# A change to a kernel

A Trainium2 kernel in raw Bass. Each change is traced through the code before it is run; then its result is given, and at the end why.

## The inputs

The reference program's inputs, by name, type and shape:

~~~text
x: float32 [8, 112, 256]
ctx_1024: float32 [8, 375, 256]
mask_SxS2_ik0: int32 [112, 375]
L0_attn_w_qkv: float32 [256, 768]
L0_attn_b_qkv: float32 [768]
L0_attn_w_out: float32 [256, 256]
L0_attn_b_out: float32 [256]
L0_xattn_Wq: float32 [256, 256]
L0_xattn_Wk: float32 [256, 256]
L0_xattn_Wv: float32 [256, 256]
L0_ffn_W1: float32 [1024, 256]
L0_ffn_b1: float32 [1024]
L0_ffn_W2: float32 [256, 1024]
L0_ffn_b2: float32 [256]
~~~

## The kernel

This version passes the check below. Parts that the changes do not touch are left out, as marked.

~~~python
from contextlib import ExitStack
import concourse.bass as bass
from concourse import mybir
ALU = mybir.AluOpType
ACT = mybir.ActivationFunctionType
AX = mybir.AxisListType
F32 = mybir.dt.float32
F32R = mybir.dt.float32r
BF16 = mybir.dt.bfloat16
I32 = mybir.dt.int32
B, S, D = 8, 112, 256
T = B * S
P = 128
KD = D // P
NH, DH = 16, 16
S2 = 375
CC, CP = 3, 125
F = 1024
FB = F // P
TC = 256
HALVES = 2
HB = B // HALVES
HT = HB * S
NG, GH = 4, 4
QUAD = 32
WARM, WARM_GAP = 30, 6
EDGE = S - 1 - 64
MAGIC = 0x5F3759DF
STRIDE, WINDOW = 32, 64
EPS = 1e-5
BIG = -1.0e30
PARTS = 3
QK = 6 * DH
QKM = QK + 2
Q_RUNS = [(0, 0, 3), (3, 0, 2), (5, 0, 1)]
K_RUNS = [(0, 0, 3), (3, 1, 2), (5, 2, 1)]
def build(nc, x, ctx_rows, ctx_cols, mask, w_qkv, b_qk, b_v, w_out, b_out, wq, wk, wv_t,
          w1_t, b1, w2_t, b2, eye, eye_b, k_ones, band, band_t, out):
    with ExitStack() as stack:
        def sb(name, shape, dt=F32, where=stack):
            return where.enter_context(nc.sbuf_tensor(name, shape, dt))
        def bank(name):
            return stack.enter_context(nc.psum_tensor(name, [P, 512], F32))
        def sem(name):
            return stack.enter_context(nc.semaphore(name))
# ... lines 46 to 60 left out
        eye_s = sb("eye_s", [P, P])
# ... lines 62 to 73 left out
        stats = sb("stats", [S, 3, B, 6])
# ... lines 75 to 79 left out
        nmax = sb("nmax", [S, NH])
        shift = sb("shift", [NH, 2, S], BF16)
# ... lines 82 to 124 left out
        parts_d = nc.dram_tensor("parts_d", (2, PARTS, P, 2, T), BF16, kind="Internal").ap()
        banks = [bank(f"bank{i}") for i in range(8)]
        def sems(names):
            return [sem(n) for n in names.split()]
# ... lines 129 to 133 left out
        st_ok, mv_ok, var_ok, root_ok, xn_ok = sems("st_ok mv_ok var_ok root_ok xn_ok")
# ... lines 135 to 139 left out
        wa_p, wa_ok, ws_ok, wsp_ok, thr_sum, thr_mean, thr_ok, low_ok, tern_ok = sems(
            "wa_p wa_ok ws_ok wsp_ok thr_sum thr_mean thr_ok low_ok tern_ok")
        s_ok, max_ok, mt_ok, sh_ok, sl_ok, shift_ld = sems("s_ok max_ok mt_ok sh_ok sl_ok shift_ld")
        wal_ok, woh_ok, wol_ok, otl_ok, xtl_ok, ytl_ok = sems("wal_ok woh_ok wol_ok otl_ok xtl_ok ytl_ok")
        st_p, exp_ok, pv_ok, ov_ok, op_ok, rec_ok, o_ok, otp_ok, ot_ok, ao_ok, x1_ok = sems(
            "st_p exp_ok pv_ok ov_ok op_ok rec_ok o_ok otp_ok ot_ok ao_ok x1_ok")
# ... lines 146 to 152 left out
        def by_vector(h, f):
            return h == 1 and f % 2 == 1
        def after(eng, signal, count):
            if count > 0:
                eng.wait_ge(signal, count)
        V0, OV, OP, SMALL, AO = 4, 4, 5, 6, 7
        XT, TT, SC, YY, PT, CO = 0, 0, 1, 2, 3, 5
        HID = (6, 7)
        OUT = (4, 0, 1, 3)
        block = stack.enter_context(nc.Block())
        @block.sync
        def _(sp):
# ... lines 165 to 192 left out
            def parts_to_dram(n):
                h, m = n // 4, n % 4
                sp.wait_ge(p3_ok, n + 1)
                sp.dma_start(parts_d[m // 2, :, :, m % 2, HT * h:HT * h + HT].rearrange("c p t -> p c t"),
                             part_s[:, m]).then_inc(pw_ok[m], 16)
# ... lines 198 to 204 left out
            for b in range(B):
                sp.wait_ge(sl_ok, b + 1)
                for r in range(2):
                    sp.dma_start(q_st[QK + r:QK + r + 1, :, S * b:S * b + S],
                                 shift[:, r, :]).then_inc(shift_ld, 16)
                for side, i in (((0, 0),), ((0, 1), (0, 2), (1, 0)), ((1, 1), (1, 2)))[b] if b < 3 else ():
                    stack_parts(1, side, i)
# ... lines 212 to 216 left out
        def _(pool):
            def ternary(i):
# ... lines 219 to 222 left out
                for c in range(KD * F // TC):
# ... lines 224 to 228 left out
                    pool.wait_ge(low_ok, 2 * n + 2)
                    pool.tensor_tensor(tf[:, sl], wf[:, sl], low_s[:, c % 2, :], ALU.subtract).then_inc(tern_ok, 1)
            pool.memset(warm_s, 0.0).then_inc(warm_ok, 1)
            pool.dma_start(eye_s[:], eye).then_inc(ld_eye, 16)
            for c in range(5):
                cols = slice(P * c, P * c + P) if c < 4 else slice(2 * D, 3 * D)
                pool.wait_ge(wh_ok, c + 1)
                pool.tensor_tensor(wl_s[:, :, cols], wqkv_s[:, :, cols], wh_s[:, :, cols].bitcast(F32),
                                   ALU.subtract).then_inc(wl_ok, 1)
            for n in range(8):
                pool.wait_ge(p2_ok, n + 1)
                pool.tensor_tensor(part_s[:, n % 4, 2, :], rest_s[:, n % 2, :], part_s[:, n % 4, 1, :],
                                   ALU.subtract).then_inc(p3_ok, 1)
                if n == 0:
                    pool.memset(ones_s[:], 1.0).then_inc(ones_ok, 1)
                    pool.memset(v_s[:, :, :, DH:DH + 1], 1.0).then_inc(vones_ok, 1)
            pool.wait_ge(woh_ok, 1)
            pool.tensor_tensor(wout_l[:], wout_s[:], wout_h[:].bitcast(F32), ALU.subtract).then_inc(wol_ok, 1)
            pool.wait_ge(ld_c, 16 * 7)
            pool.wait_ge(xn_ok, B)
# ... lines 249 to 251 left out
            pool.wait_ge(xnp_ok, 2 * KD)
            pool.tensor_tensor(wvt_l[:], wvt_s[:], wvt_h[:].bitcast(F32), ALU.subtract).then_inc(wol_ok, 1)
            def ctx_cols_load(c):
                cols = slice(2 * S2 * c, 2 * S2 * (c + 1))
                pool.dma_start(ctx_t[:, :, cols], ctx_cols[:, cols].rearrange("(k p) t -> p k t", p=P)).then_inc(ld_ctxt[c], 16)
            def ctx_rows_load(c):
                rows = slice(2 * CC * c, 2 * CC * (c + 1))
                pool.dma_start(ctx_r[:, rows, :],
                               ctx_rows.rearrange("(c p) d -> p c d", p=CP)[:, rows, :]).then_inc(ld_ctxr[c], 16)
# ... lines 261 to 271 left out
            for c in range(HB):
# ... lines 273 to 275 left out
                ctx_rows_load(c)
            pool.wait_ge(thr_sum, 1)
            pool.tensor_scalar(thr[:, 0, :], thr[:, 0, :], 1.0 / (F * D), 1e-8, ALU.mult, ALU.max).then_inc(thr_mean, 1)
            pool.wait_ge(thr_mean, 1)
# ... lines 280 to 287 left out
        def _(act):
            def wide(n, at=0):
                return banks[n][:, at:at + KD * S].rearrange("p (k s) -> p k s", k=KD)
            def rows_out(h):
                for k in range(KD):
                    act.wait_ge(xnp_ok, KD * h + k + 1)
                    act.copy(xnh_t[:, k, HT * h:HT * h + HT], banks[k][:, 0:HT]).then_inc(xnt_ok, 1)
            def first_part(n):
                act.wait_ge(qkp_ok, n + 1)
                after(act, pw_ok[n % 4], 16 * (n // 4))
                act.activation(part_s[:, n % 4, 0, :], banks[2 + n % 2][:, 0:HT], ACT.Identity,
                               bias=bqk_s[:, n % 4:n % 4 + 1]).then_inc(p1_ok, 1)
            def second_part(n):
                act.wait_ge(r1_ok, n + 1)
                act.copy(part_s[:, n % 4, 1, :], rest_s[:, n % 2, :]).then_inc(p2_ok, 1)
            for c in range(5):
                cols = slice(P * c, P * c + P) if c < 4 else slice(2 * D, 3 * D)
                act.wait_ge(*((ld_qk, 32) if c < 4 else (ld_v, 32)))
                act.copy(wh_s[:, :, cols], wqkv_s[:, :, cols]).then_inc(wh_ok, 1)
            rows_out(0)
            first_part(0)
# ... lines 309 to 318 left out
            for m in range(KD):
                act.wait_ge(wa_p, m + 1)
                act.copy(wa_h[:, m, :], banks[m][:, 0:D]).then_inc(wa_ok, 1)
            act.copy(wout_h[:], wout_s[:]).then_inc(woh_ok, 1)
            def shift_high(b):
                act.wait_ge(mt_ok, b + 1)
                after(act, shift_ld, 32 * b)
                act.copy(shift[:, 0, :], banks[SMALL][0:NH, 0:S]).then_inc(sh_ok, 1)
            def values_out(b):
                act.wait_ge(pv_ok, NG * b + NG)
                after(act, op_ok, b)
                act.copy(ov_s[:], banks[OV][:, 0:NG * S].rearrange("p (g s) -> p g s", g=NG)).then_inc(ov_ok, 1)
            def probs(b, g):
                n = NG * b + g
                act.wait_ge(st_p, n + 1)
                after(act, pv_ok, n - 1)
                act.activation(pt_s[:, g % 2, :, :],
                               banks[2 + g % 2][0:S, 0:GH * S].rearrange("p (h s) -> p h s", h=GH),
                               ACT.Exp, scale=DH ** -0.5).then_inc(exp_ok, 1)
            def heads_out(b):
                act.wait_ge(otp_ok, b + 1)
                after(act, ao_ok, b)
                act.copy(ot_h[:], wide(SMALL)).then_inc(ot_ok, 1)
            def a_slot(b):
                if 0 <= b - 1 < B:
                    shift_high(b - 1)
                if 0 <= b - 3 < B:
                    values_out(b - 3)
                if 0 <= b - 2 < B:
                    probs(b - 2, 0)
                    probs(b - 2, 1)
                if 0 <= b - 3 < B:
                    heads_out(b - 3)
                if b == 3:
                    act.wait_ge(wol_ok, 1)
                    act.copy(wvt_h[:], wvt_s[:]).then_inc(woh_ok, 1)
                if 0 <= b - 2 < B:
                    probs(b - 2, 2)
                    probs(b - 2, 3)
            def norm_out(b):
                act.wait_ge(xtp_ok, b + 1)
                after(act, ttp_ok, b)
                act.copy(xt_h[:], wide(XT)).then_inc(xt_ok, 1)
            def query_out(b):
                act.wait_ge(ttp_ok, b + 1)
                after(act, s2_ok, b)
                act.copy(tt_s[:], wide(TT, KD * S)).then_inc(tt_ok, 1)
            def cross_probs(b):
                act.wait_ge(nm2_ok, b + 1)
                after(act, ptp_ok, b)
                after(act, r2_ok, b)
                act.activation(p2_s[:], sc_s[:], ACT.Exp, bias=red_s[:, 0:1],
                               accum_out=red_s[:, 1:2]).then_inc(e2_ok, 1)
            def probs_out(b):
                act.wait_ge(ptp_ok, b + 1)
                after(act, yp_ok, b)
                act.copy(p2t_s[:], banks[PT][0:CP, 0:CC * S].rearrange("p (c s) -> p c s", c=CC)).then_inc(pt_ok, 1)
            def context_out(b):
                act.wait_ge(yp_ok, b + 1)
                after(act, co_ok, b)
                act.copy(yt_h[:], wide(YY)).then_inc(yt_ok, 1)
            def x_slot(b):
                if 0 <= b - 1 < B:
                    probs_out(b - 1)
                if b + 1 < B:
                    norm_out(b + 1)
                if b < B:
                    cross_probs(b)
                if 0 <= b - 1 < B:
                    context_out(b - 1)
                if b + 1 < B:
                    query_out(b + 1)
            def ffn_in(h):
                for k in range(KD):
                    act.wait_ge(x3p_ok, KD * h + k + 1)
                    act.copy(xh_t[:, k, HT * h:HT * h + HT], banks[HID[k]][:, 0:HT]).then_inc(x3h_ok, 1)
            def ffn_hidden(h, f):
                n = FB * h + f
                act.wait_ge(hp_ok, n + 1)
                after(act, hl_ok, n - 3)
                act.activation(h_s[:, n % 4, :], banks[HID[n % 2]][:, 0:HT], ACT.Gelu,
                               bias=b1_s[:, f:f + 1]).then_inc(h_ok, 1)
                if not by_vector(h, f):
                    act.wait_ge(h_ok, n + 1)
                    act.copy(hh_s[:, f, HT * h:HT * h + HT], h_s[:, n % 4, :]).then_inc(hh_ok, 1)
            for b in range(B):
                a_slot(b)
            shift_high(B - 1)
            values_out(B - 3)
            probs(B - 2, 0)
            probs(B - 2, 1)
            norm_out(0)
            heads_out(B - 3)
            probs(B - 2, 2)
            probs(B - 2, 3)
            query_out(0)
            values_out(B - 2)
            probs(B - 1, 0)
            probs(B - 1, 1)
            cross_probs(0)
            norm_out(1)
            heads_out(B - 2)
            probs(B - 1, 2)
            query_out(1)
            probs(B - 1, 3)
            values_out(B - 1)
            probs_out(0)
            norm_out(2)
            cross_probs(1)
            heads_out(B - 1)
            context_out(0)
            query_out(2)
            for b in range(2, B - 1):
                x_slot(b)
            act.wait_ge(ld_c, 16 * 7)
            ffn_in(0)
            probs_out(B - 2)
            context_out(B - 2)
            cross_probs(B - 1)
            act.wait_ge(s2_ok, B)
            ffn_hidden(0, 0)
            ffn_hidden(0, 1)
            probs_out(B - 1)
            ffn_hidden(0, 2)
            context_out(B - 1)
            for f in range(3, FB):
                ffn_hidden(0, f)
# ... lines 446 to 449 left out
        def _(dve):
            def row_stats(n, b):
                dve.bn_stats(stats[:, n, b, :], (x_s if n == 0 else x1_s)[:, b, :]).then_inc(st_ok, 1)
            def root_guess(n, h):
                cols = slice(HB * h, HB * h + HB)
                call = HALVES * n + h
                dve.wait_ge(st_ok, HB * (call + 1))
                for b in range(HB * h, HB * h + HB):
                    dve.bn_aggr(mv[:, n, b, :], stats[:, n, b, :]).then_inc(mv_ok, 1)
                dve.wait_ge(mv_ok, HB * (call + 1))
                v = var[:, n, cols]
                dve.tensor_scalar(v, mv[:, n, cols, 1], EPS, None, ALU.add).then_inc(var_ok, 1)
                dve.wait_ge(var_ok, call + 1)
                dve.tensor_scalar(root[:, n, 0, cols].bitcast(I32), v.bitcast(I32), -0.5, float(MAGIC),
                                  ALU.mult, ALU.add).then_inc(root_ok, 1)
            def newton_step(n, h, i):
                cols = slice(HB * h, HB * h + HB)
                v, y, done = var[:, n, cols], root[:, n, i, cols], 10 * (HALVES * n + h) + 3 * i
                dve.wait_ge(root_ok, done + 1)
                dve.tensor_tensor(tmp[:, 0, cols], y, y, ALU.mult).then_inc(root_ok, 1)
                dve.wait_ge(root_ok, done + 2)
                dve.scalar_tensor_tensor(tmp[:, 1, cols], tmp[:, 0, cols], -0.5, v,
                                         ALU.mult, ALU.mult).then_inc(root_ok, 1)
                dve.wait_ge(root_ok, done + 3)
                dve.scalar_tensor_tensor(root[:, n, i + 1, cols], tmp[:, 1, cols], 1.5, y,
                                         ALU.add, ALU.mult).then_inc(root_ok, 1)
            def inverse_root(n, h):
                root_guess(n, h)
                for i in range(3):
                    newton_step(n, h, i)
                dve.wait_ge(root_ok, 10 * (HALVES * n + h + 1))
            def normalize(dst, n, b, signal):
                dve.tensor_scalar(dst, (x_s if n == 0 else x1_s)[:, b, :], mv[:, n, b, 0:1], root[:, n, 3, b:b + 1],
                                  ALU.subtract, ALU.mult).then_inc(signal, 1)
            def remainder(n):
                dve.wait_ge(p1_ok, n + 1)
                after(dve, p3_ok, n - 1)
                dve.scalar_tensor_tensor(rest_s[:, n % 2, :], banks[2 + n % 2][:, 0:HT], bqk_s[:, n % 4:n % 4 + 1],
                                         part_s[:, n % 4, 0, :], ALU.add, ALU.subtract).then_inc(r1_ok, 1)
            def rows_low(h):
                for k in range(KD):
                    dve.wait_ge(xnt_ok, KD * h + k + 1)
                    dve.tensor_tensor(xnl_t[:, k, HT * h:HT * h + HT], banks[k][:, 0:HT],
                                      xnh_t[:, k, HT * h:HT * h + HT].bitcast(F32), ALU.subtract).then_inc(xnl_ok, 1)
            def add_value_bias(b):
                dve.wait_ge(ld_v, 32)
                dve.wait_ge(vp_ok, b + 1)
                dve.tensor_tensor(v_s[:, b, :, 0:DH],
                                  banks[V0 + b % 4][0:S, 0:D].rearrange("p (h d) -> p h d", h=NH),
                                  bv_s[:].rearrange("p (h d) -> p h d", h=NH), ALU.add).then_inc(v_ok, 1)
            dve.wait_ge(ld_x[0], 16)
            for b in range(HB):
# ... lines 502 to 529 left out
            for b in range(HB, B):
                add_value_bias(b)
            def weight_sum(i, k):
                dve.wait_ge(ld_w[i], 32)
                n = KD * F // 4
                w = (w1_s, w2_s)[i]
                dve.tensor_reduce(wsum[:, i, k:k + 1], w[:].rearrange("p a b -> p (a b)")[:, n * k:n * k + n],
                                  AX.X, ALU.add, apply_absolute_value=True).then_inc(ws_ok, 1)
            def weight_totals():
                dve.wait_ge(wsp_ok, 1)
                dve.tensor_reduce(thr[:, 0, :], banks[AO][:, 0:8].rearrange("p (i k) -> p i k", k=4),
                                  AX.X, ALU.add).then_inc(thr_sum, 1)
            def low_part(low, high, bank_n, done, n, signal):
                dve.wait_ge(done, n + 1)
                dve.tensor_tensor(low[:], banks[bank_n][:, 0:KD * S].rearrange("p (k s) -> p k s", k=KD),
                                  high[:].bitcast(F32), ALU.subtract).then_inc(signal, 1)
            def query_key_weights_low():
                for m in range(KD):
                    dve.wait_ge(wa_ok, m + 1)
                    dve.tensor_tensor(wa_l[:, m, :], banks[m][:, 0:D], wa_h[:, m, :].bitcast(F32),
                                      ALU.subtract).then_inc(wal_ok, 1)
            def clear_values_bank():
                dve.wait_ge(v_ok, B)
                dve.memset(banks[OV][:, 0:NG * S], 0.0).then_inc(ovz_ok, 1)
            def cross_mask():
                dve.wait_ge(ld_c, 16 * 7)
                dve.tensor_scalar(mask_s, mask_i[:], 0.0, BIG, ALU.is_equal, ALU.mult).then_inc(mask_ok, 1)
            def shift_low(b):
                dve.wait_ge(sh_ok, b + 1)
                dve.tensor_tensor(shift[:, 1, :], banks[SMALL][0:NH, 0:S], shift[:, 0, :], ALU.subtract).then_inc(sl_ok, 1)
            def row_max(b, g):
                dve.wait_ge(s_ok, NG * b + g + 1)
                if g == 0:
                    after(dve, mt_ok, b)
                dve.tensor_reduce(nmax[:, GH * g:GH * g + GH],
                                  banks[g % 2][0:S, 0:GH * S].rearrange("p (h s) -> p h s", h=GH),
                                  AX.X, ALU.max, negate=True).then_inc(max_ok, 1)
            def divide(b):
                dve.wait_ge(op_ok, b + 1)
                after(dve, otp_ok, b)
                o = banks[OP][0:S, :].rearrange("p (h d) -> p h d", d=QUAD)
                dve.reciprocal(rec_s[:], o[:, :, DH]).then_inc(rec_ok, 1)
                dve.wait_ge(rec_ok, b + 1)
                dve.tensor_tensor(o_s[:].rearrange("p (h d) -> p h d", h=NH), o[:, :, 0:DH],
                                  rec_s[:].unsqueeze(2).to_broadcast([S, NH, DH]), ALU.mult).then_inc(o_ok, 1)
            def heads_low(b):
                after(dve, ao_ok, b)
                low_part(ot_l, ot_h, SMALL, ot_ok, b, otl_ok)
            def norm_low(b):
                after(dve, ttp_ok, b)
                low_part(xt_l, xt_h, XT, xt_ok, b, xtl_ok)
            def context_low(b):
                after(dve, co_ok, b)
                low_part(yt_l, yt_h, YY, yt_ok, b, ytl_ok)
            def residual(b):
                dve.wait_ge(ao_ok, b + 1)
                dve.wait_ge(xb_ok, b + 1)
                dve.tensor_tensor(x1_s[:, b, :], banks[AO][0:S, 0:D], x_s[:, b, :], ALU.add).then_inc(x1_ok, 1)
                dve.wait_ge(x1_ok, b + 1)
                row_stats(1, b)
            def a_slot(b):
                if 0 <= b - 1 < B:
                    shift_low(b - 1)
                if b < B:
                    row_max(b, 0)
                if 0 <= b - 3 < B:
                    divide(b - 3)
                if b < B:
                    for g in range(1, NG):
                        row_max(b, g)
                        if b == 1 and g == 1:
                            clear_values_bank()
                        if 0 <= b - 3 and g == 2:
                            heads_low(b - 3)
                        if 4 <= b < 7 and 3 * (b - 4) + g - 1 < 8:
                            weight_sum((3 * (b - 4) + g - 1) // 4, (3 * (b - 4) + g - 1) % 4)
                        if b == B - 1:
                            if g == 1:
                                root_guess(1, 0)
                            newton_step(1, 0, g - 1)
                            if g == 2:
                                weight_totals()
                if 0 <= b - 3 < B:
                    residual(b - 3)
            def norm_rows(b):
                after(dve, xtp_ok, b)
                normalize(xr_s[:], 1, b, xr_ok)
            def cross_max(b):
                dve.wait_ge(s2_ok, b + 1)
                after(dve, e2_ok, b)
                dve.scalar_tensor_tensor(sc_s[:], banks[SC][0:S, 0:S2], D ** -0.5, mask_s,
                                         ALU.mult, ALU.add).then_inc(sc_ok, 1)
                dve.wait_ge(sc_ok, b + 1)
                dve.tensor_reduce(red_s[:, 0:1], sc_s[:], AX.X, ALU.max, negate=True).then_inc(nm2_ok, 1)
            def cross_reciprocal(b):
                dve.wait_ge(e2_ok, b + 1)
                after(dve, x2_ok, b - 1)
                dve.reciprocal(rec2_s[:, b % 2:b % 2 + 1], red_s[:, 1:2]).then_inc(r2_ok, 1)
            def cross_residual(b):
                dve.wait_ge(co_ok, b + 1)
                dve.wait_ge(r2_ok, b + 1)
                dve.scalar_tensor_tensor(x1_s[:, b, :], banks[CO][0:S, 0:D], rec2_s[:, b % 2:b % 2 + 1],
                                         x1_s[:, b, :], ALU.mult, ALU.add).then_inc(x2_ok, 1)
                dve.wait_ge(x2_ok, b + 1)
                row_stats(2, b)
            def ffn_norm(b):
                dve.wait_ge(root_ok, 10 * (2 * HALVES + b // HB + 1))
                normalize(xn_s[:, b, :], 2, b, xn_ok)
            def ffn_in(h):
                for k in range(KD):
                    dve.wait_ge(x3h_ok, KD * h + k + 1)
                    dve.tensor_tensor(xl_t[:, k, HT * h:HT * h + HT], banks[HID[k]][:, 0:HT],
                                      xh_t[:, k, HT * h:HT * h + HT].bitcast(F32), ALU.subtract).then_inc(x3l_ok, 1)
            def ffn_hidden(h, f):
                n = FB * h + f
# ... lines 645 to 649 left out
                else:
                    dve.wait_ge(hh_ok, f + 1 if h == 0 else FB + f // 2 + 1)
                dve.tensor_tensor(hl_s[:, f, toks], h_s[:, n % 4, :], hh_s[:, f, toks].bitcast(F32),
                                  ALU.subtract).then_inc(hl_ok, 1)
            def ffn_out(b):
                dve.wait_ge(f_ok, b + 1)
                dve.wait_ge(xb2_ok, b + 1)
                dve.tensor_tensor(x_s[:, b, :], banks[OUT[b % 4]][0:S, 0:D], x_s[:, b, :], ALU.add).then_inc(y2_ok, 1)
            query_key_weights_low()
            for b in range(B):
                a_slot(b)
            dve.wait_ge(root_ok, 10 * (HALVES + 1))
            norm_rows(0)
            shift_low(B - 1)
            divide(B - 3)
            cross_mask()
            norm_low(0)
            norm_rows(1)
            heads_low(B - 3)
            residual(B - 3)
            divide(B - 2)
            cross_max(0)
            cross_reciprocal(0)
            norm_low(1)
            norm_rows(2)
            heads_low(B - 2)
            residual(B - 2)
            divide(B - 1)
            cross_max(1)
            norm_low(2)
            norm_rows(3)
            heads_low(B - 1)
            cross_reciprocal(1)
            context_low(0)
            residual(B - 1)
            cross_residual(0)
            root_guess(1, 1)
            cross_max(2)
            norm_low(3)
            newton_step(1, 1, 0)
            cross_reciprocal(2)
            newton_step(1, 1, 1)
            context_low(1)
            cross_residual(1)
            newton_step(1, 1, 2)
            dve.wait_ge(root_ok, 10 * 2 * HALVES)
            norm_rows(4)
            for b in (3, 4):
                cross_max(b)
                norm_low(b + 1)
                norm_rows(b + 2)
                cross_reciprocal(b)
                context_low(b - 1)
                cross_residual(b - 1)
            cross_max(5)
            norm_low(6)
            root_guess(2, 0)
            norm_rows(7)
            newton_step(2, 0, 0)
            cross_reciprocal(5)
            newton_step(2, 0, 1)
            context_low(4)
            cross_residual(4)
            newton_step(2, 0, 2)
            dve.wait_ge(xnp_ok, 4)
            cross_max(6)
            norm_low(7)
            ffn_norm(0)
            cross_reciprocal(6)
            ffn_norm(1)
            context_low(5)
            ffn_norm(2)
            ffn_norm(3)
            cross_residual(5)
            ffn_in(0)
            cross_max(7)
            context_low(6)
            cross_reciprocal(7)
            cross_residual(6)
            for f in range(2):
                ffn_hidden(0, f)
            context_low(7)
            cross_residual(7)
            root_guess(2, 1)
            for f in range(2, 5):
                ffn_hidden(0, f)
                newton_step(2, 1, f - 2)
            for f in range(5, FB):
                ffn_norm(f - 1)
# ... lines 739 to 751 left out
        def _(pe):
            def rows_to_columns(h, first, signal, to=(0, 1)):
                for k in range(KD):
                    for i in range(HB):
                        pe.wait_ge(xn_ok, first + HB * h + i + 1)
                        if first == 0:
                            after(pe, xnl_ok, KD * h)
                        mm = pe.transpose(banks[to[k]][:, S * i:S * i + S],
                                          xn_s[:, HB * h + i, P * k:P * k + P], eye_s[0:S, 0:S])
                    mm.then_inc(signal, 1)
            def split_over_k(out, lhs, rhs):
                for k in range(KD):
                    mm = pe.matmul(out, lhs(k), rhs(k), start=(k == 0), stop=(k == KD - 1))
                return mm
            def exact_product(out, left, right, late, late_low=None):
                products = ((0, 0), (1, 0), (0, 1)) if late == "right" else ((0, 0), (0, 1), (1, 0))
                for i, (a, b) in enumerate(products):
                    if i == 2 and late_low:
                        pe.wait_ge(*late_low)
                    for k in range(KD):
                        mm = pe.matmul(out, left[a](k), right[b](k), start=(i == 0 and k == 0),
                                       stop=(i == 2 and k == KD - 1))
                return mm
            def both(high, low, a, b):
                return [lambda k: high[:, k, a:b], lambda k: low[:, k, a:b]]
            def query_key_block(n):
                h, m = n // 4, n % 4
                after(pe, r1_ok, n - 1)
                pe.wait_ge(wh_ok, m + 1)
                pe.wait_ge(wl_ok, m + 1)
                exact_product(banks[2 + n % 2][:, 0:HT], both(wh_s, wl_s, P * m, P * m + P),
                              both(xnh_t, xnl_t, HT * h, HT * h + HT), "right",
                              (xnl_ok, KD * (h + 1))).then_inc(qkp_ok, 1)
            def value_rows(b):
                after(pe, v_ok, b - 3)
                pe.wait_ge(wh_ok, 5)
                pe.wait_ge(wl_ok, 5)
                exact_product(banks[V0 + b % 4][0:S, 0:D], both(xnh_t, xnl_t, S * b, S * b + S),
                              both(wh_s, wl_s, 2 * D, 3 * D), "left",
                              (xnl_ok, KD * (b // HB + 1))).then_inc(vp_ok, 1)
            def keep_warm(count):
                for _ in range(count):
                    pe.matmul(banks[AO][:, 0:HT], warm_s[:, 0:P], warm_s, start=True, stop=True)
# ... lines 795 to 811 left out
            def query_key_weights(m):
                split_over_k(banks[m][:, 0:D], lambda k: wq_s[:, k, P * m:P * m + P],
                             lambda k: wk_s[:, k, :]).then_inc(wa_p, 1)
# ... lines 815 to 830 left out
            def scores(b, g):
                after(pe, max_ok, NG * b + g - 1)
                masked_scores(g % 2, band_s, q_st, k_st, slice(S * b, S * b + S), g, QK, s_ok)
            def scores_t(b, g):
                if g == 0:
                    pe.wait_ge(shift_ld, 32 * (b + 1))
                after(pe, exp_ok, NG * b + g - 1)
                masked_scores(2 + g % 2, bandt_s, k_st, q_st, slice(S * b, S * b + S), g, QKM, st_p)
            def values(b, g):
                pe.wait_ge(exp_ok, NG * b + g + 1)
                if g == 0:
                    after(pe, ov_ok, b)
                for i in range(GH):
                    mm = pe.matmul(banks[OV][QUAD * i:QUAD * i + DH + 1, S * g:S * g + S], v_s[:, b, GH * g + i, :],
                                   pt_s[:, g % 2, i, :], start=True, stop=True)
                mm.then_inc(pv_ok, 1)
            def values_to_rows(b):
                pe.wait_ge(ov_ok, b + 1)
                after(pe, o_ok, b)
                for g in range(NG):
                    mm = pe.transpose(banks[OP][0:S, P * g:P * g + P], ov_s[:, g, :], eye_s[:])
                mm.then_inc(op_ok, 1)
            def heads_to_columns(b):
                pe.wait_ge(o_ok, b + 1)
                pe.wait_ge(sl_ok, min(B, b + 3))
                for k in range(KD):
                    mm = pe.transpose(banks[SMALL][:, S * k:S * k + S], o_s[:, P * k:P * k + P], eye_s[0:S, 0:S])
                mm.then_inc(otp_ok, 1)
            def max_to_columns(b):
                pe.wait_ge(max_ok, NG * b + NG)
                after(pe, sl_ok, b)
                after(pe, otl_ok, b - 2)
                pe.transpose(banks[SMALL][0:NH, 0:S], nmax[:], eye_s[0:S, 0:S]).then_inc(mt_ok, 1)
            def project(b):
                pe.wait_ge(ot_ok, b + 1)
                after(pe, x1_ok, b)
                pe.wait_ge(wol_ok, 1)
                exact_product(banks[AO][0:S, 0:D], both(ot_h, ot_l, 0, S), both(wout_h, wout_l, 0, D), "left",
                              (otl_ok, b + 1)).then_inc(ao_ok, 1)
            def weight_sums():
                pe.wait_ge(ws_ok, 8)
                pe.wait_ge(ones_ok, 1)
                pe.wait_ge(x1_ok, 4)
                pe.matmul(banks[AO][:, 0:8], ones_s[:], wsum[:].rearrange("p a b -> p (a b)"),
                          start=True, stop=True).then_inc(wsp_ok, 1)
            def a_slot(b):
                for g in range(NG):
                    if b == B - 1 and g == 1:
                        weight_sums()
                    if b < B:
                        scores(b, g)
                    if b < 2:
                        keep_warm(1)
                    if 0 <= b - 2 < B:
                        scores_t(b - 2, g)
                        if g:
                            if b == 2 and g == 1:
                                pe.wait_ge(ovz_ok, 1)
                                pe.wait_ge(vones_ok, 1)
                            values(b - 2, g - 1)
                    if 0 <= b - 3 < B:
                        if g == 0:
                            values_to_rows(b - 3)
                        if g == 1:
                            heads_to_columns(b - 3)
                        if g == 3:
                            if b == B - 1:
                                pe.wait_ge(thr_sum, 1)
                            project(b - 3)
                if 0 <= b - 2 < B:
                    values(b - 2, NG - 1)
                if b < B:
                    max_to_columns(b)
            def norm_to_columns(b):
                pe.wait_ge(xr_ok, b + 1)
                after(pe, tt_ok, b)
                for k in range(KD):
                    mm = pe.transpose(banks[XT][:, S * k:S * k + S], xr_s[:, P * k:P * k + P], eye_s[0:S, 0:S])
                mm.then_inc(xtp_ok, 1)
            def queries(b):
                pe.wait_ge(xt_ok, b + 1)
                pe.wait_ge(xtl_ok, b + 1)
                for m in range(KD):
                    mm = exact_product(banks[TT][:, S * (KD + m):S * (KD + m + 1)],
                                       both(wa_h, wa_l, P * m, P * m + P), both(xt_h, xt_l, 0, S), "right")
                mm.then_inc(ttp_ok, 1)
            def cross_scores(b):
                pe.wait_ge(tt_ok, b + 1)
                pe.wait_ge(ld_ctxt[b // 2], 16)
                after(pe, sc_ok, b)
                split_over_k(banks[SC][0:S, 0:S2], lambda k: tt_s[:, k, :],
                             lambda k: ctx_t[:, k, S2 * b:S2 * b + S2]).then_inc(s2_ok, 1)
            def probs_to_columns(b):
                pe.wait_ge(e2_ok, b + 1)
                after(pe, pt_ok, b)
                for c in range(CC):
                    mm = pe.transpose(banks[PT][0:CP, S * c:S * c + S], p2_s[:, CP * c:CP * c + CP], eye_s[0:S, 0:S])
                mm.then_inc(ptp_ok, 1)
            def weighted_context(b):
                pe.wait_ge(pt_ok, b + 1)
                pe.wait_ge(ld_ctxr[b // 2], 16)
                after(pe, ytl_ok, b)
                for m in range(KD):
                    for c in range(CC):
                        mm = pe.matmul(banks[YY][:, S * m:S * m + S], ctx_r[:, b * CC + c, P * m:P * m + P],
                                       p2t_s[:, c, :], start=(c == 0), stop=(c == CC - 1))
                mm.then_inc(yp_ok, 1)
            def cross_project(b):
                pe.wait_ge(yt_ok, b + 1)
                after(pe, x2_ok, b)
                pe.wait_ge(wol_ok, 2)
                exact_product(banks[CO][0:S, 0:D], both(yt_h, yt_l, 0, S), both(wvt_h, wvt_l, 0, D), "left",
                              (ytl_ok, b + 1)).then_inc(co_ok, 1)
            def x_slot(b):
                if 0 <= b - 1 < B:
                    probs_to_columns(b - 1)
                if b < B:
                    cross_scores(b)
                if b + 1 < B:
                    norm_to_columns(b + 1)
                if 0 <= b - 1 < B:
                    weighted_context(b - 1)
                if b + 1 < B:
                    queries(b + 1)
                if 0 <= b - 1 < B:
                    cross_project(b - 1)
            def ffn_in(h):
                after(pe, h_ok, FB * h)
                rows_to_columns(h, B, x3p_ok, HID)
            def ffn_hidden(h, f):
                n = FB * h + f
                if f == 0:
                    pe.wait_ge(x3l_ok, KD * h + KD)
                after(pe, h_ok, n - 1)
                for k in range(KD):
                    for j, part in enumerate((xh_t, xl_t)):
                        mm = pe.matmul(banks[HID[n % 2]][:, 0:HT], w1_r[:, k, P * f:P * f + P],
                                       part[:, k, HT * h:HT * h + HT], start=(k == 0 and j == 0),
                                       stop=(k == KD - 1 and j == 1))
                mm.then_inc(hp_ok, 1)
            def ffn_out(b):
                after(pe, y2_ok, b - 3)
                for f in range(FB):
                    pe.wait_ge(hl_ok, FB * (b // HB) + f + 1)
                    for j, part in enumerate((hh_s, hl_s)):
                        mm = pe.matmul(banks[OUT[b % 4]][0:S, 0:D], part[:, f, S * b:S * b + S], w2_r[:, f, :],
                                       start=(f == 0 and j == 0), stop=(f == FB - 1 and j == 1))
                mm.then_inc(f_ok, 1)
            pe.wait_ge(ld_c, 16 * 7)
            pe.wait_ge(kones_ok, 16)
            pe.wait_ge(wal_ok, KD)
            pe.wait_ge(r1_ok, 8)
            for b in range(B):
                if b % HB == 0:
                    pe.wait_ge(qk_ld[b // HB], 16 * (len(Q_RUNS) + len(K_RUNS)))
                a_slot(b)
            scores_t(B - 2, 0)
            values_to_rows(B - 3)
            scores_t(B - 2, 1)
            values(B - 2, 0)
            norm_to_columns(0)
            heads_to_columns(B - 3)
            scores_t(B - 2, 2)
            values(B - 2, 1)
            scores_t(B - 2, 3)
            values(B - 2, 2)
            project(B - 3)
            queries(0)
            values(B - 2, 3)
            scores_t(B - 1, 0)
            values_to_rows(B - 2)
            cross_scores(0)
            scores_t(B - 1, 1)
            values(B - 1, 0)
            norm_to_columns(1)
            heads_to_columns(B - 2)
            scores_t(B - 1, 2)
            values(B - 1, 1)
            queries(1)
            scores_t(B - 1, 3)
            values(B - 1, 2)
            project(B - 2)
            values(B - 1, 3)
            probs_to_columns(0)
            cross_scores(1)
            values_to_rows(B - 1)
            norm_to_columns(2)
            weighted_context(0)
            heads_to_columns(B - 1)
            queries(2)
            project(B - 1)
            cross_project(0)
            for b in range(2, B - 1):
                x_slot(b)
            pe.wait_ge(otl_ok, B)
            pe.wait_ge(x1_ok, B)
            ffn_in(0)
            probs_to_columns(B - 2)
            cross_scores(B - 1)
            weighted_context(B - 2)
            pe.wait_ge(tern_ok, KD * F // TC)
            ffn_hidden(0, 0)
            cross_project(B - 2)
            ffn_hidden(0, 1)
            probs_to_columns(B - 1)
            ffn_hidden(0, 2)
            weighted_context(B - 1)
            ffn_hidden(0, 3)
            cross_project(B - 1)
            for f in range(4, FB):
                ffn_hidden(0, f)
# ... lines 1042 to 1055 left out
def kernel(**inputs):
# ... lines 1057 to 1059 left out
    def rows(a):
        return np.ascontiguousarray(a)
# ... lines 1062 to 1094 left out
    aps = {name: nc.dram_tensor(name, a.shape, mybir.dt.from_np(a.dtype), kind="ExternalInput").ap()
           for name, a in arrays.items()}
    out = nc.dram_tensor("out", (B, S, D), F32, kind="ExternalOutput").ap()
# ... lines 1098 to 1100 left out
~~~

## The check

Each version is built for the chip and then run in the instruction-level simulator with its race detector on. The run must end, and the outputs must be finite and agree with the reference within bounds. A version can fail by a data race, a semaphore race, a deadlock, NaN or inf, wrong values, a read of memory that it has not written, or a refusal by the build. The simulator fills memory that was never written with NaN and refuses most reads of bytes that still belong to an earlier tile. The race detector takes semaphore waits and drains, with what follows from them, as order. Queue order serves between TensorE's matmuls and transposes, except in the row-tile case below; on another engine it does not order a compute instruction's write after an earlier compute instruction's read, whatever the distance. It also counts as data races, when nothing orders them, two engines on one PSUM bank and 32-partition quadrant, reads included; two matmuls from different row tiles of one tiling mode into one bank and quadrant; and two Pool instructions in which different Q7 cores both read or both write the same 16 partitions, the cores being counted from each operand's start partition. A wait on an engine's compute instruction covers its earlier compute instructions. Most reads of SBUF or PSUM bytes last written under another tensor's name are refused, padding included.

## Change 1, to the kernel above

~~~diff
--- before.py
+++ after.py
@@ -323,7 +323,7 @@
             def shift_high(b):
                 act.wait_ge(mt_ok, b + 1)
                 after(act, shift_ld, 32 * b)
-                act.copy(shift[:, 0, :], banks[SMALL][0:NH, 0:S]).then_inc(sh_ok, 1)
+                act.copy(shift[:, 0, :], banks[OP][0:NH, 0:S]).then_inc(sh_ok, 1)
             def values_out(b):
                 act.wait_ge(pv_ok, NG * b + NG)
                 after(act, op_ok, b)
@@ -344,17 +344,13 @@
                     shift_high(b - 1)
                 if 0 <= b - 3 < B:
                     values_out(b - 3)
-                if 0 <= b - 2 < B:
-                    probs(b - 2, 0)
-                    probs(b - 2, 1)
-                if 0 <= b - 3 < B:
-                    heads_out(b - 3)
                 if b == 3:
                     act.wait_ge(wol_ok, 1)
                     act.copy(wvt_h[:], wvt_s[:]).then_inc(woh_ok, 1)
-                if 0 <= b - 2 < B:
-                    probs(b - 2, 2)
-                    probs(b - 2, 3)
+                for g in range(NG if b >= 2 else 0):
+                    if g == 3 and b >= 3:
+                        heads_out(b - 3)
+                    probs(b - 2, g)
             def norm_out(b):
                 act.wait_ge(xtp_ok, b + 1)
                 after(act, ttp_ok, b)
@@ -378,16 +374,11 @@
                 after(act, co_ok, b)
                 act.copy(yt_h[:], wide(YY)).then_inc(yt_ok, 1)
             def x_slot(b):
-                if 0 <= b - 1 < B:
-                    probs_out(b - 1)
-                if b + 1 < B:
-                    norm_out(b + 1)
-                if b < B:
-                    cross_probs(b)
-                if 0 <= b - 1 < B:
-                    context_out(b - 1)
-                if b + 1 < B:
-                    query_out(b + 1)
+                norm_out(b + 1)
+                probs_out(b - 1)
+                context_out(b - 1)
+                cross_probs(b)
+                query_out(b + 1)
             def ffn_in(h):
                 for k in range(KD):
                     act.wait_ge(x3p_ok, KD * h + k + 1)
@@ -408,31 +399,31 @@
             probs(B - 2, 0)
             probs(B - 2, 1)
             norm_out(0)
+            probs(B - 2, 2)
             heads_out(B - 3)
-            probs(B - 2, 2)
             probs(B - 2, 3)
             query_out(0)
             values_out(B - 2)
             probs(B - 1, 0)
             probs(B - 1, 1)
+            norm_out(1)
             cross_probs(0)
-            norm_out(1)
+            probs(B - 1, 2)
             heads_out(B - 2)
-            probs(B - 1, 2)
+            probs(B - 1, 3)
             query_out(1)
-            probs(B - 1, 3)
             values_out(B - 1)
+            norm_out(2)
             probs_out(0)
-            norm_out(2)
+            context_out(0)
             cross_probs(1)
             heads_out(B - 1)
-            context_out(0)
             query_out(2)
             for b in range(2, B - 1):
                 x_slot(b)
             act.wait_ge(ld_c, 16 * 7)
+            probs_out(B - 2)
             ffn_in(0)
-            probs_out(B - 2)
             context_out(B - 2)
             cross_probs(B - 1)
             act.wait_ge(s2_ok, B)
@@ -556,7 +547,7 @@
                 dve.tensor_scalar(mask_s, mask_i[:], 0.0, BIG, ALU.is_equal, ALU.mult).then_inc(mask_ok, 1)
             def shift_low(b):
                 dve.wait_ge(sh_ok, b + 1)
-                dve.tensor_tensor(shift[:, 1, :], banks[SMALL][0:NH, 0:S], shift[:, 0, :], ALU.subtract).then_inc(sl_ok, 1)
+                dve.tensor_tensor(shift[:, 1, :], banks[OP][0:NH, 0:S], shift[:, 0, :], ALU.subtract).then_inc(sl_ok, 1)
             def row_max(b, g):
                 dve.wait_ge(s_ok, NG * b + g + 1)
                 if g == 0:
@@ -588,29 +579,26 @@
                 dve.wait_ge(x1_ok, b + 1)
                 row_stats(1, b)
             def a_slot(b):
-                if 0 <= b - 1 < B:
+                if b >= 1:
                     shift_low(b - 1)
-                if b < B:
-                    row_max(b, 0)
-                if 0 <= b - 3 < B:
-                    divide(b - 3)
-                if b < B:
-                    for g in range(1, NG):
-                        row_max(b, g)
-                        if b == 1 and g == 1:
-                            clear_values_bank()
-                        if 0 <= b - 3 and g == 2:
-                            heads_low(b - 3)
-                        if 4 <= b < 7 and 3 * (b - 4) + g - 1 < 8:
-                            weight_sum((3 * (b - 4) + g - 1) // 4, (3 * (b - 4) + g - 1) % 4)
-                        if b == B - 1:
-                            if g == 1:
-                                root_guess(1, 0)
-                            newton_step(1, 0, g - 1)
-                            if g == 2:
-                                weight_totals()
-                if 0 <= b - 3 < B:
-                    residual(b - 3)
+                if b >= 4:
+                    residual(b - 4)
+                for g in range(NG):
+                    row_max(b, g)
+                    if b == 1 and g == 1:
+                        clear_values_bank()
+                    if b >= 3 and g == 1:
+                        divide(b - 3)
+                    if b >= 3 and g == 3:
+                        heads_low(b - 3)
+                    if 4 <= b < 7 and g and 3 * (b - 4) + g - 1 < 8:
+                        weight_sum((3 * (b - 4) + g - 1) // 4, (3 * (b - 4) + g - 1) % 4)
+                    if b == B - 1 and g:
+                        if g == 1:
+                            root_guess(1, 0)
+                        newton_step(1, 0, g - 1)
+                        if g == 3:
+                            weight_totals()
             def norm_rows(b):
                 after(dve, xtp_ok, b)
                 normalize(xr_s[:], 1, b, xr_ok)
@@ -661,66 +649,67 @@
             dve.wait_ge(root_ok, 10 * (HALVES + 1))
             norm_rows(0)
             shift_low(B - 1)
+            residual(B - 4)
+            cross_mask()
             divide(B - 3)
-            cross_mask()
             norm_low(0)
             norm_rows(1)
             heads_low(B - 3)
             residual(B - 3)
+            cross_max(0)
             divide(B - 2)
-            cross_max(0)
-            cross_reciprocal(0)
             norm_low(1)
             norm_rows(2)
+            cross_reciprocal(0)
             heads_low(B - 2)
             residual(B - 2)
-            divide(B - 1)
-            cross_max(1)
             norm_low(2)
             norm_rows(3)
+            cross_max(1)
+            divide(B - 1)
+            context_low(0)
+            cross_reciprocal(1)
             heads_low(B - 1)
-            cross_reciprocal(1)
-            context_low(0)
             residual(B - 1)
             cross_residual(0)
+            norm_low(3)
             root_guess(1, 1)
             cross_max(2)
-            norm_low(3)
             newton_step(1, 1, 0)
+            context_low(1)
             cross_reciprocal(2)
             newton_step(1, 1, 1)
-            context_low(1)
             cross_residual(1)
             newton_step(1, 1, 2)
             dve.wait_ge(root_ok, 10 * 2 * HALVES)
             norm_rows(4)
             for b in (3, 4):
-                cross_max(b)
                 norm_low(b + 1)
                 norm_rows(b + 2)
+                cross_max(b)
+                context_low(b - 1)
                 cross_reciprocal(b)
-                context_low(b - 1)
                 cross_residual(b - 1)
+            norm_low(6)
+            norm_rows(7)
             cross_max(5)
-            norm_low(6)
             root_guess(2, 0)
-            norm_rows(7)
+            context_low(4)
+            cross_reciprocal(5)
             newton_step(2, 0, 0)
-            cross_reciprocal(5)
+            cross_residual(4)
             newton_step(2, 0, 1)
-            context_low(4)
-            cross_residual(4)
+            norm_low(7)
             newton_step(2, 0, 2)
+            cross_max(6)
             dve.wait_ge(xnp_ok, 4)
-            cross_max(6)
-            norm_low(7)
             ffn_norm(0)
+            context_low(5)
             cross_reciprocal(6)
             ffn_norm(1)
-            context_low(5)
+            cross_residual(5)
             ffn_norm(2)
             ffn_norm(3)
-            cross_residual(5)
             ffn_in(0)
             cross_max(7)
             context_low(6)
@@ -847,20 +836,21 @@
             def values_to_rows(b):
                 pe.wait_ge(ov_ok, b + 1)
                 after(pe, o_ok, b)
+                pe.wait_ge(sl_ok, min(B, b + 3))
                 for g in range(NG):
                     mm = pe.transpose(banks[OP][0:S, P * g:P * g + P], ov_s[:, g, :], eye_s[:])
                 mm.then_inc(op_ok, 1)
             def heads_to_columns(b):
                 pe.wait_ge(o_ok, b + 1)
-                pe.wait_ge(sl_ok, min(B, b + 3))
+                after(pe, otl_ok, b)
                 for k in range(KD):
                     mm = pe.transpose(banks[SMALL][:, S * k:S * k + S], o_s[:, P * k:P * k + P], eye_s[0:S, 0:S])
                 mm.then_inc(otp_ok, 1)
             def max_to_columns(b):
                 pe.wait_ge(max_ok, NG * b + NG)
                 after(pe, sl_ok, b)
-                after(pe, otl_ok, b - 2)
-                pe.transpose(banks[SMALL][0:NH, 0:S], nmax[:], eye_s[0:S, 0:S]).then_inc(mt_ok, 1)
+                after(pe, o_ok, b - 2)
+                pe.transpose(banks[OP][0:NH, 0:S], nmax[:], eye_s[0:S, 0:S]).then_inc(mt_ok, 1)
             def project(b):
                 pe.wait_ge(ot_ok, b + 1)
                 after(pe, x1_ok, b)
@@ -881,26 +871,24 @@
                         scores(b, g)
                     if b < 2:
                         keep_warm(1)
-                    if 0 <= b - 2 < B:
+                    if b >= 2:
                         scores_t(b - 2, g)
                         if g:
                             if b == 2 and g == 1:
                                 pe.wait_ge(ovz_ok, 1)
                                 pe.wait_ge(vones_ok, 1)
                             values(b - 2, g - 1)
-                    if 0 <= b - 3 < B:
-                        if g == 0:
-                            values_to_rows(b - 3)
-                        if g == 1:
-                            heads_to_columns(b - 3)
-                        if g == 3:
-                            if b == B - 1:
-                                pe.wait_ge(thr_sum, 1)
-                            project(b - 3)
-                if 0 <= b - 2 < B:
+                    if b >= 3 and g == 1:
+                        values_to_rows(b - 3)
+                    if b >= 3 and g == 2:
+                        heads_to_columns(b - 3)
+                if b >= 2:
                     values(b - 2, NG - 1)
-                if b < B:
-                    max_to_columns(b)
+                max_to_columns(b)
+                if b >= 3:
+                    if b == B - 1:
+                        pe.wait_ge(thr_sum, 1)
+                    project(b - 3)
             def norm_to_columns(b):
                 pe.wait_ge(xr_ok, b + 1)
                 after(pe, tt_ok, b)
@@ -942,18 +930,12 @@
                 exact_product(banks[CO][0:S, 0:D], both(yt_h, yt_l, 0, S), both(wvt_h, wvt_l, 0, D), "left",
                               (ytl_ok, b + 1)).then_inc(co_ok, 1)
             def x_slot(b):
-                if 0 <= b - 1 < B:
-                    probs_to_columns(b - 1)
-                if b < B:
-                    cross_scores(b)
-                if b + 1 < B:
-                    norm_to_columns(b + 1)
-                if 0 <= b - 1 < B:
-                    weighted_context(b - 1)
-                if b + 1 < B:
-                    queries(b + 1)
-                if 0 <= b - 1 < B:
-                    cross_project(b - 1)
+                norm_to_columns(b + 1)
+                probs_to_columns(b - 1)
+                cross_scores(b)
+                weighted_context(b - 1)
+                queries(b + 1)
+                cross_project(b - 1)
             def ffn_in(h):
                 after(pe, h_ok, FB * h)
                 rows_to_columns(h, B, x3p_ok, HID)
@@ -985,36 +967,36 @@
                     pe.wait_ge(qk_ld[b // HB], 16 * (len(Q_RUNS) + len(K_RUNS)))
                 a_slot(b)
             scores_t(B - 2, 0)
-            values_to_rows(B - 3)
             scores_t(B - 2, 1)
             values(B - 2, 0)
+            values_to_rows(B - 3)
             norm_to_columns(0)
-            heads_to_columns(B - 3)
             scores_t(B - 2, 2)
             values(B - 2, 1)
+            heads_to_columns(B - 3)
             scores_t(B - 2, 3)
             values(B - 2, 2)
-            project(B - 3)
             queries(0)
             values(B - 2, 3)
+            project(B - 3)
             scores_t(B - 1, 0)
-            values_to_rows(B - 2)
             cross_scores(0)
             scores_t(B - 1, 1)
             values(B - 1, 0)
+            values_to_rows(B - 2)
             norm_to_columns(1)
-            heads_to_columns(B - 2)
             scores_t(B - 1, 2)
             values(B - 1, 1)
-            queries(1)
+            heads_to_columns(B - 2)
             scores_t(B - 1, 3)
             values(B - 1, 2)
+            queries(1)
+            values(B - 1, 3)
             project(B - 2)
-            values(B - 1, 3)
+            norm_to_columns(2)
             probs_to_columns(0)
             cross_scores(1)
             values_to_rows(B - 1)
-            norm_to_columns(2)
             weighted_context(0)
             heads_to_columns(B - 1)
             queries(2)
@@ -1024,8 +1006,8 @@
                 x_slot(b)
             pe.wait_ge(otl_ok, B)
             pe.wait_ge(x1_ok, B)
+            probs_to_columns(B - 2)
             ffn_in(0)
-            probs_to_columns(B - 2)
             cross_scores(B - 1)
             weighted_context(B - 2)
             pe.wait_ge(tern_ok, KD * F // TC)
~~~

### Trace

1. The hunks, in order.
   - ACT `shift_high`: reads `banks[OP]` (5) instead of `banks[SMALL]` (6).
   - ACT `a_slot`: `wvt_h` copy before the probs; `heads_out(b-3)` between probs 2 and 3.
   - ACT `x_slot`: order norm_out, probs_out, context_out, cross_probs, query_out.
   - ACT tail: reordered.
   - DVE `shift_low`: reads bank 5.
   - DVE `a_slot`: `residual(b-4)` at the start, `divide` at g=1, `heads_low` and `weight_totals` at g=3.
   - DVE tail: `residual(B-4)` added, rest reordered.
   - PE `values_to_rows`: gains the `sl_ok` wait. `heads_to_columns` waits `otl_ok`. `max_to_columns` waits `o_ok` b-2 and writes bank 5.
   - PE `a_slot`: rows at g=1, heads at g=2, project last.
   - PE `x_slot`, tail and the `probs_to_columns(B - 2)` position: reordered.

2. Does bank 5 keep one user at a time? Its users are `max_to_columns(b)` (PE), `shift_high(b)` (ACT), `shift_low(b)` (DVE), `values_to_rows` (PE), `divide` (DVE), later `CO`. Slot 3: `values_to_rows(0)` waits `sl_ok` min(8,3)=3. That is `shift_low(2)`, itself behind `sh_ok` 3, so both readers of shift 2 are done. `divide(0)` waits `op_ok` 1. `max_to_columns(3)` waits `o_ok` 1, which is `divide(0)`. Slot 7: rows 4 wait `sl_ok` 7, `max_to_columns(7)` waits `o_ok` 5. Tail: rows 5 wait `sl_ok` 8. ACT's `shift_high(b-1)` starts only on `mt_ok`, which followed `o_ok` b-3, so it cannot meet `divide(b-4)`; `divide(b-3)` is behind `sl_ok` b. Every pair is ordered.

3. First use of bank 5: `value_rows(5)` and `add_value_bias(5)` used it. `max_to_columns(0)` waits `max_ok` 4, issued by DVE after all the biases; the check lets that wait cover them. Last use: `cross_project(0)` follows `project(7)`, which waits `ot_ok` 8, hence `otp_ok` 8, hence `o_ok` 8. Bank 5 is free.

4. Is bank 6 guarded without the shift traffic? `heads_to_columns(b)` waits `otl_ok` b, so `heads_low(b-1)` has read it, and that read followed `ot_ok` b from ACT. Before `ffn_in(0)`, `pe.wait_ge(otl_ok, B)` and `pe.wait_ge(x1_ok, B)` cover banks 6 and 7.

5. The `shift` buffer: `after(act, shift_ld, 32 * b)` still precedes the overwrite, and both DMAs of a trip follow `sl_ok`. Operands keep shape and partitions 0:16; ACT and DVE may read PSUM, DVE with one PSUM input. Legal.

6. Do the delayed residuals break counts? Slots 4..7 run residual 0..3; the tail runs 4, 5, 6, 7. In slot 7, `weight_sums` needs `x1_ok` 4: `residual(3)` opens DVE slot 7, and its `ao_ok` 4 comes from `project(3)` at the end of PE slot 6. `root_guess(1, 0)` waits `st_ok` 12 = 8+4, all issued. `project(b-3)` waits `x1_ok` b-3, satisfied by `residual(b-4)` in the same slot. `root_guess(1,1)` waits 16 after residual 7; `root_guess(2,0)` waits 20 = 16 + cross residuals 0..3, the last in loop trip b=4. These close.

7. Bank 7 in slot 7: PE writes sums after `x1_ok` 4; `weight_totals` reads after `wsp_ok`; `project(4)` waits `thr_sum` 1. DVE reaches `weight_totals` after `heads_low(4)`, which needs `heads_out(4)`, which needs `heads_to_columns(4)` at g=2. None needs `project(4)`.

8. Steady slot b=5, cycle hunt.
   - PE g=1: `values(3,0)` needs probs(3,0) and `ov_ok` 3; rows 2 need `sl_ok` 5, from slot 4's `mt_ok` 5.
   - DVE: `row_max(5,1)`, then `divide(2)` with `op_ok` 3.
   - PE g=2: heads 2 need `o_ok` 3.
   - ACT: probs(3,2) needs `pv_ok` 13, from `values(3,0)`; then `heads_out(2)`; then probs(3,3).
   - PE: `scores(5,3)` needs `max_ok` 22, which is `row_max(5,1)`. `values(3,3)` needs probs(3,3). `project(2)` needs `ot_ok` 3 and `otl_ok` 3.
   
   No cycle. In slot 3 the moved `wol_ok` 1 wait depends on Pool's `wout_l` step, behind `woh_ok` 1 and the finished part loop only.

9. First half of the tail. Does anything wait backwards? Rows 5 need `sl_ok` 8: DVE issues `norm_rows(0)`, `shift_low(7)` first. `divide(5)` gets `op_ok` 6. `norm_low(0)` needs `norm_out(0)`, placed after probs(6,1), whose `pv_ok` is 24. Heads 5 follow; `project(5)` needs `x1_ok` 5, from `residual(4)`. `cross_scores(0)` needs `query_out(0)`, behind probs(6,3). `cross_max(0)` then precedes `divide(6)`, whose rows come from PE after `values(7,0)`: `exp_ok` 29 and `ov_ok` 7 are on ACT before any item that needs `divide(6)`.

10. Second half. `norm_out(1)` has `xtp_ok` 2; `cross_probs(0)` has `nm2_ok` 1. `heads_out(6)` needs heads 6, after `values(7,1)`. Probs(7,3) then releases `values(7,3)` and `project(6)`, so `residual(6)` passes. `norm_to_columns(2)` needs `tt_ok` 2, from `query_out(1)`, served by `queries(1)` earlier on PE. `cross_scores(1)`, `cross_max(1)`, rows 7, `divide(7)`: in order. `context_low(0)` needs `context_out(0)`, from `weighted_context(0)`, whose `pt_ok` 1 is already reached. `cross_probs(1)` follows and precedes `heads_out(7)`; it has `nm2_ok` 2 and `r2_ok` 1. `heads_low(7)`, `project(7)`, `residual(7)` follow.

11. `x_slot(3)`: PE `norm_to_columns(4)` needs `xr_ok` 5 and `tt_ok` 4; `norm_rows(4)` was issued before the DVE loop. DVE `cross_max(3)`, after `norm_low(4)` and `norm_rows(5)`, needs `s2_ok` 4. ACT reaches `context_out(2)` on `yp_ok` 3, after `cross_scores(3)`. `cross_probs(3)` then serves `cross_reciprocal(3)`; `cross_project(2)` serves `cross_residual(2)`. Bank 0: `norm_to_columns(b+1)` waits `tt_ok` b+1, and `queries(b)` had waited `xtl_ok` b+1, so both readers are done.

12. End: `probs_to_columns(6)` needs `e2_ok` 7, from `cross_probs(6)`, from `cross_max(6)`, issued before the norms. `ffn_in(0)` needs `xn_ok` 12; `ffn_norm(3)` lies behind `cross_residual(5)`, whose `co_ok` 6 comes from `x_slot(6)`. ACT `probs_out(6)` has its `ptp_ok` 7 before `ffn_in(0)`. It advances. `ffn_norm(0)` keeps `root_ok` 50 and `xnp_ok` 4.

13. Same-engine write after read on DVE: `rec_s` is covered by `otp_ok` b. `sc_s` is covered by `e2_ok` b. For `x1_s[:, b]` in `cross_residual(b)`, `co_ok` b+1 descends from `xr_ok` b+1, covering `norm_rows(b)` and earlier reads. `rec2_s` keeps `x2_ok` b-1.

14. Weighing: lines 249 to 251 and `masked_scores` are out of sight, and no guess is made about them. No fault was found. The riskiest new access is the write of `max_to_columns` to bank 5 between rows and `divide`; `after(pe, o_ok, b - 2)` closes it, with `pe.wait_ge(sl_ok, min(B, b + 3))` on the other side. The forecast is that the version passes.

Verdict before the run: it passes the check (chance of passing: 93 in 100).

### Result

The version passed the check.

## Why change 1 passed

A near version failed with a data race:

~~~text
RaceCondition: Single-core race (core 0)
READ(stats) without proper synchronization with prior op WRITE(stats) which is DVE instruction #190, but this READ is only synchronized with DVE instructions through #189.
Prior Instruction I-1165 : DVE BNStats wait:S[x1_ok]>=8 out=[dt.float32@stats_set+90:[[144, 112], [1, 6]]] in=[dt.float32@x1_s_set+1792:[[2048, 112], [1, 256]]]  update:S[st_ok]++1
Current Instruction I-1173 : DVE BNStatsAggregate out=[dt.float32@mv_set+30:[[48, 112], [1, 2]]] in=[dt.float32@stats_set+90:[[144, 112], [1, 6]]]  update:S[mv_ok]++1
~~~

From that version to this one:

~~~diff
--- before.py
+++ after.py
@@ -671,6 +671,6 @@
             cross_reciprocal(1)
             heads_low(B - 1)
+            residual(B - 1)
             cross_residual(0)
-            residual(B - 1)
             norm_low(3)
             root_guess(1, 1)
@@ -1001,6 +1001,6 @@
             heads_to_columns(B - 1)
             queries(2)
+            project(B - 1)
             cross_project(0)
-            project(B - 1)
             for b in range(2, B - 1):
                 x_slot(b)
~~~

`st_ok` is one counter for every `row_stats` call, and `root_guess` waits only for a total: `dve.wait_ge(st_ok, HB * (call + 1))`. `root_guess(1, 1)` has call 3, so it waits for 16. Those 16 must be 8 from layer 0 (their calls are left out; the constants 4 and 8 imply them) and 8 from `residual(0)` to `residual(7)`. In this version `residual(B - 1)` stands before `cross_residual(0)`, so its `bn_stats` is the sixteenth increment and `row_stats(2, 0)` the seventeenth.

The near version swaps the two. After `residual(6)` the count is 15. `cross_residual(0)` makes it 16, and `residual(7)` makes it 17, so the wait for 16 passes without the last statistics. The message names this pair. The write at `stats_set+90` is 1·48 + 7·6, which is layer 1, row 7. The read by `BNStatsAggregate` writes `mv_set+30`, which is 16 + 14. The write is #190, while order reaches only #189, likely the residual add that `x1_ok` 8 covers.

The rule comes from the message and the check's terms: a read needs a wait or an explicit drain that covers its write, even on one engine. The VectorE page also says that the DRAIN does not make such a read safe. Other DVE instructions lie between this pair; stale data on a chip was not run.

The trace in hindsight. Step 6 decides the real risk: "`root_guess(1,1)` waits 16 after residual 7", and "20 = 16 + cross residuals 0..3". Both recount correctly. Its count of 20 shows that the cross residuals feed the same counter, but it does not say that `cross_residual(0)` must therefore stand after `residual(7)`, and step 14 names bank 5 as the riskiest place instead. Step 13 lists DVE buffers but leaves out `stats`. The pass agrees with the bank 5 and bank 6 ordering of steps 2 to 4 and the absence of a cycle in steps 8 to 12, in the simulator only. Step 6 relies on eight layer 0 increments whose calls are left out.

To carry over. When calls that raise one shared counter are reordered, recount which call delivers the increment that each fixed total waits for; a total can be reached by a later phase's increment while the needed write is still uncovered.
